# A change to a kernel

A Trainium2 kernel in raw Bass. Each change is traced through the code before it is run; then its result is given, and at the end why.

## The inputs

From the reference program:

~~~python
kernel_name = 'mk_adaln_ffn_d2_seqx_r8_7a10b1'
~~~

The reference program's inputs, by name, type and shape:

~~~text
x: float32 [128, 32, 128]
cond_8: float32 [128, 8]
L0_cond_W_base: float32 [128, 128]
L0_cond_b_base: float32 [128]
L0_cond_As: float32 [8, 16, 128]
L0_cond_Bs: float32 [8, 128, 16]
L0_ffn_weight: float32 [128, 128]
L0_ffn_gamma: float32 [128]
L0_ffn_beta: float32 [128]
L1_cond_skill_gate: float32 [8, 128, 512]
L1_cond_skill_up: float32 [8, 128, 512]
L1_cond_skill_down: float32 [8, 512, 128]
L1_cond_shared_gate: float32 [128, 512]
L1_cond_shared_up: float32 [128, 512]
L1_cond_shared_down: float32 [512, 128]
L1_ffn_w_gate: float32 [384, 128]
L1_ffn_w_up: float32 [384, 128]
L1_ffn_w_down: float32 [128, 384]
~~~

## The kernel

This version passes the check below. Parts that the changes do not touch are left out, as marked.

~~~python
from contextlib import ExitStack
import concourse.bass as bass
from concourse import mybir
F32 = mybir.dt.float32
F32R = mybir.dt.float32r
BF16 = mybir.dt.bfloat16
I32 = mybir.dt.int32
I16 = mybir.dt.int16
U16 = mybir.dt.uint16
U32 = mybir.dt.uint32
ALU = mybir.AluOpType
ACT = mybir.ActivationFunctionType
X = mybir.AxisListType.X
XY = mybir.AxisListType.XY
ADD, SUB, MUL = ALU.add, ALU.subtract, ALU.mult
T = 32
E = 8
PT = 16
NT = 30
WIDE = 6
NARROW = 14
NM = WIDE + NARROW
NSLOT = PT * NT
XR = 4
DW = 136
RM = 12582912.0
J0 = 2
WRING = 5
class Waits:
    def __init__(self, e):
        self.e, self.passed = e, {}
    def wait_ge(self, sem, n):
        if n > self.passed.get(sem.name, 0):
            self.e.wait_ge(sem, n)
            self.passed[sem.name] = n
def program(nc, x, cond, Wb, bb, As, Bs, fw, gamma, beta, sg, su, sd, hg, hu, hd, wg, wu, wd, out):
    ctx = ExitStack()
    with ctx:
        base = 16512
        off = [base]
        def at(name, shape, dt, o=None):
            n = 2 if dt in (BF16, I16, U16) else 4
            for d in shape[1:]:
                n *= d
            n = (n + 31) // 32 * 32
            if o is None:
                o = off[0]
                off[0] += n
            assert o + n <= 229344, (name, o + n)
            return nc.alloc_sbuf_tensor_at(name, shape, dt, offset=o)
        def sem(name):
            return ctx.enter_context(nc.semaphore(name))
        ps = ctx.enter_context(nc.psum_tensor("ps", [128, 4096], F32))
        bank = [ps[:, 512 * i:512 * i + 512] for i in range(8)]
        X1 = at("X1", [128, T, 128], F32)
        WT = at("WT", [128, 2, 2, 512], F32R, base)
        identF = at("identF", [128, 128], F32)
        WQ = at("WQ", [128, 9, 128], F32)
        S = at("S", [128, 192], F32)
# ... lines 60 to 64 left out
        WD = at("WD", [128, 2, E * 512], F32R)
        Wr = at("Wr", [128, 3, 2, 2, 512], F32R)
        RX = off[0]
        XT = at("XT", [128, 2, T, 128], F32R)
        C = at("C", [128, T * DW], F32)
        RH = off[0]
# ... lines 71 to 74 left out
        RQ = off[0]
        xg = at("xg", [128, XR, 2, PT * T], F32R)
        off[0] = RQ + 24576
        tern = at("tern", [128, 128], BF16)
        RS = off[0]
        SHh = [at(f"SHh{m}", [128, 512], F32R) for m in range(2)]
        SHl = [at(f"SHl{m}", [128, 512], F32R) for m in range(2)]
        SD = at("SD", [128, 2, 512], F32R)
        WFh = at("WFh", [128, 6, 128], F32R)
        WFl = at("WFl", [128, 6, 128], F32R)
        WFd = at("WFd", [128, 3, 128], F32)
        colI = at("colI", [1, NSLOT], I32)
        Wt = at("Wt", [128, NSLOT], F32)
# ... lines 88 to 95 left out
        xTh = at("xTh", [128, 3, 512], F32R)
# ... lines 97 to 108 left out
        ones = at("ones", [128, 128], F32)
        tri = at("tri", [128, 128], F32)
        ctr = at("ctr", [128, 128], F32)
        Pm = at("Pm", [128, NSLOT], F32)
        iof = at("iof", [128, NSLOT], F32)
        ioi = at("ioi", [128, NSLOT], I32)
        vint = at("vint", [128, NSLOT + 8], I32)
        vneg = at("vneg", [128, NSLOT], F32, off[0] - 4 * (NSLOT + 8))
        tmpQ = at("tmpQ", [128, NSLOT], F32, off[0] - 8 * NSLOT - 4 * 8)
        bcI = at("bcI", [128, 1], I32)
        bcF = at("bcF", [128, 1], F32)
        etF = at("etF", [1, 32], F32)
        ST = at("ST", [128, 2, 8], F32)
        KC = at("KC", [128, 8], F32)
# ... lines 123 to 125 left out
        WbTh = at("WbTh", [128, 128], F32R)
# ... lines 127 to 129 left out
        BT = at("BT", [128, 128], F32)
        w2T = at("w2T", [128, 128], F32)
        grow = at("grow", [1, 3, 128], F32)
        KS = at("KS", [128, 4, 2, 12], F32)
        RT = at("RT", [128, 8, 8], F32)
# ... lines 135 to 141 left out
        xnT = at("xnT", [128, T * 128], F32, RQ)
# ... lines 143 to 146 left out
        U = at("U", [128, 3, 4096], F32, R1 + 49152)
        G = at("G", [128, 3, 4096], F32, RH)
        tS = at("tS", [128, 4, 1024], F32, R1)
        U_i = at("U_i", [128, 3, 4096], I16, R1)
        UA = at("UA", [128, 12, 1024], I16, R1 + 16384)
# ... lines 152 to 155 left out
        xscr = nc.dram_tensor("xscr", (128, T * 128), F32, kind="Internal").ap()
        wscr = nc.dram_tensor("wscr", (E * 128, 2048), F32, kind="Internal").ap()
# ... lines 158 to 168 left out
        p_xt, p_wt, p_rows, p_hid, p_z, p_var, p_rst, p_route, p_w2 = (
            sem(n) for n in ("p_xt", "p_wt", "p_rows", "p_hid", "p_z", "p_var", "p_rst", "p_route", "p_w2"))
        a_exp, a_xh, a_wt, a_rows, a_sq, a_zg, a_beta, a_whi = (
            sem(n) for n in ("a_exp", "a_xh", "a_wt", "a_rows", "a_sq", "a_zg", "a_beta", "a_whi"))
        d_xl, d_wt, d_rows, d_hid, d_var, d_xn, d_mx1 = (
            sem(n) for n in ("d_xl", "d_wt", "d_rows", "d_hid", "d_var", "d_xn", "d_mx1"))
        d_rt, d_w2, d_hot, d_absw, d_place, d_parts, d_tern, d_ord, d_et = (
            sem(n) for n in ("d_rt", "d_w2", "d_hot", "d_absw", "d_place", "d_parts", "d_tern", "d_ord", "d_et"))
        k_tab, d_tab, p_tab, d_sel = sem("k_tab"), sem("d_tab"), sem("p_tab"), sem("d_sel")
        k_whi, k_wlo, k_rst = sem("k_whi"), sem("k_wlo"), sem("k_rst")
        d_col, p_max, d_top, d_inv = sem("d_col"), sem("p_max"), sem("d_top"), sem("d_inv")
        d_sc = sem("d_sc")
# ... lines 181 to 187 left out
        d_bits, k_zero, p_wf, a_wf, d_wf, d_mxc = (
            sem(n) for n in ("d_bits", "k_zero", "p_wf", "a_wf", "d_wf", "d_mxc"))
        a_ci, k_ci, k_xch, k_cf, k_xcl, d_xcl = (
            sem(n) for n in ("a_ci", "k_ci", "k_xch", "k_cf", "k_xcl", "d_xcl"))
# ... lines 192 to 197 left out
        QSC, XSC, XIV, XPQ = 1, 2, 3, 4
        GSC, GIV, GIX, GPQ, GPR, USC, UIV, UIX = range(5, 13)
        YSC, YIV, YIX, OUS, OUR, OSC, ORC, OIX = range(13, 21)
        RMC, ONE = S4[:, 36:37], S4[0:1, 40:41]
        A0, A1, AZ, AV, AR = (bank[0], bank[1]), bank[2], bank[3], bank[4], (bank[5], bank[7])
        BG, BU, BY, BX = (bank[0], bank[1]), (bank[2], bank[3]), (bank[4], bank[5]), (bank[6], bank[7])
        NG, NR, HK = 2 * E, 2 * E + 3, 4 * J0
        IOTA, PART, TRI0, IDENT, TRI, CTR, HALVES, MEAN, NONE, PLACES = 3, 4, 5, 6, 7, 8, 9, 10, 11, 12
        SPLITS = (0, 2, 2, 1, 2, 1, 2, 1, 1, 2, 3, 2)
        NP = sum(SPLITS[:9])
        LARGEST = {10: 0, 12: 1, 14: 2, 18: 3, 22: 4, 26: 5, 32: 6, 33: 7}
        WDS = {0: (0,), 1: (1, 2), 2: (3,), 3: (4, 5), 4: (6,), 5: (7,)}
        WTURN = (20, 22, 24)
        SPAN = {"": slice(0, 512), "a": slice(0, 256), "b": slice(256, 512)}
        def stored(k):
            return 16 * len(range(k, NG, WRING))
        WHY = "made from the slots' rows alone"
        def on_pool(m):
            return m < 4 or (HK <= m <= 29 and m % 2 == 0)
        def low_at(m):
            return (k_shl if on_pool(m) else d_shl), sum(on_pool(x) == on_pool(m) for x in range(m + 1))
        def c_there(j):
            return (a_ci, j + 1) if j < 3 else (k_ci, j - 2)
        def c_low_there(j):
            return (k_xcl, j // 2 - 1) if j in (5, 7) else (d_xcl, (1, 2, 3, 4, 5, 0, 6)[j])
        def cols(j):
            return slice(512 * j, 512 * j + 512)
        def wide_c(A):
            return A.rearrange("p (t b) -> p t b", t=4)
        def group(j):
            return C[:, 4 * DW * j:4 * DW * (j + 1)].rearrange("p (t b) -> p t b", t=4)[:, :, 0:128]
        def spot(r):
            return C[:, bass.ds(r, T, step=DW)]
        def place(n):
            return (n if n < HK else n + 2) % 4
        def half(q, h):
            return slice(256 * (q % 2) + 128 * h, 256 * (q % 2) + 128 * h + 128)
        TILES = [16, 17, 0, 18, 19, 1, 20, 21, 2, 22, 23, 3, 24, 25, 4, 26, 27, 5, 28, 29]
        def size(i):
            return 16 if TILES[i] < 16 else 12
        def pair(s):
            return s % 2
        def rows(A, s, b=0):
            return A[:, 2 * b:2 * b + 2, 0:T * size(s // 2)]
        def x_half(a, j):
            return XT[:, a, 4 * j:4 * j + 4, :].rearrange("p t b -> p (t b)")
        Sb = S4[:, 0:36]
        w9 = WQ[:, :, :].rearrange("p k (q i) -> p (k q) i", i=32)
        def wide(c):
            return c.rearrange("p (q a) -> p q a", a=1).broadcast_to([128, 36, 32])
        SX, IX, SU, IU, SG_, IG, SGQ, S2, I2, S3, I3, SXQ, SGR, TMP, MXC, MXG, MXU, MX2, MX3, RC = range(44, 64)
        GM, UM, G2M, OM = 66, 78, 90, 104
        def col(k):
            return S[:, k:k + 1]
        def slot(s):
            return ps[:, 1024 * s:1024 * s + 1024]
        def sloti(s):
            return slot(s).bitcast(I32)
        def pc(p):
            return slice(1024 * p, 1024 * p + 1024)
        HALF = {"": slice(0, 1024), "a": slice(0, 512), "b": slice(512, 1024)}
        ORDER = [(q, jp) for jp in range(4) for q in range(3)]
        PIECE = [4 * q + jp for q, jp in ORDER]
        POOLED = (1, 3, 5, 7, 8, 10)
# ... lines 262 to 266 left out
        PE_ORDER = "u0 u1 gt gsp u2 u3 u4 u5 u6 u7 u8 u9 u10 u11 ut usp".split()
        ACT_ORDER = ("e0 e1 q0 e2 s0 e3 s3 e4 s1 e5 e6 q2 e7 e8 s2 e9 s5 q6 s7 e10 e11 s6 q4 q9 s4 s10 s9 A8 s8 A7 q11 A3 s11 A2 "
                     "A6 A0 A10 A4 A5 A9 A1 Q0 Q1 Q2 Q3 Q4 Q5 Q6 Q7 Q8 Q9 Q10 A11 Q11").split()
        DVE_ORDER = ("gtop gsc r2 r1 y0 r0 r4 m0 r5 r3 r6 r7 m1 r9 y2 r8 r10 m2 r11 um m5 utop y6 usc m3 y4 y9 m6 m9 m4 m10 "
                     "y11 m11 m7 m8").split()
        POOL_ORDER = ("q7 q1 q3 t0 q10 t3 t1 y1 q5 y3 t2 t5 y5 t7 q8 t6 y7 t4 t9 t10 t8 y10 t11 y8 "
                      "v0 v1 v2 v3 v4 v5 v6 v7 v8 v9 v10 v11").split()
        OF = {0: 2, 2: 3, 4: 3, 6: 2, 9: 1, 11: 3}
        def nth(order, step):
            return sum(k[0] == step[0] and k[1:2].isdigit() for k in order[:order.index(step) + 1])
        TAKEN = [int(k[1:]) for k in POOL_ORDER if k[0] == "t" and int(k[1:]) in POOLED]
        def pooled_nth(step):
            return sum(k[0] == step[0] and int(k[1:]) in POOLED for k in POOL_ORDER[:POOL_ORDER.index(step) + 1] if k[1:].isdigit())
        def runs(j):
            kinds = [4 * q + j // 2 in POOLED for q in range(3)]
            cuts = [q for q in range(3) if q == 0 or kinds[q] != kinds[q - 1]] + [3]
            return [(a_, b_, kinds[a_]) for a_, b_ in zip(cuts, cuts[1:])]
        def part(j, a_, b_):
            return ps[:, 1536 * (j % 2):1536 * (j % 2) + 1536].bitcast(I32).rearrange("p (q n) -> p q n", q=3)[:, :, 128 * a_:128 * b_]
        PARTS = [(0, 1, 2, 3, 4), (0, 2, 4), (0, 2, 4)] + 5 * [(0, 4)]
        OPARTS = [sum(len(x) - 1 for x in PARTS[:j + 1]) for j in range(8)]
        def o_part(j, t):
            return (OPARTS[j - 1] if j else 0) + sum(x <= t for x in PARTS[j][:-1])
        def home(j, t):
            return bank[0 if (j, t // 2) == (7, 1) else 6 + j % 2]
        block = ctx.enter_context(nc.Block())
        @block.tensor
        def _(e):
            w = Waits(e)
            def turn(o_, i_):
                return e.transpose(o_, i_, identF[:, :])
            def mm(o_, l, r, start=True, stop=True):
                return e.matmul(o_, l, r, start=start, stop=stop, skip_group_check=True)
            def busy(k, B, w_, x_):
                for _ in range(k):
                    mm(B, w_, x_)
            def turn_max(k, B, src):
                w.wait_ge(d_col, k + 1)
                turn(B[0:1, 0:128], src).then_inc(p_max, 1)
            def spread_max(k, B):
                w.wait_ge(d_top, k + 1)
                mm(B[:, 128:129], ONE.broadcast_to([1, 128]), S4[0:1, 41 + k:42 + k]).then_inc(p_max, 1)
# ... lines 309 to 313 left out
            def hidden(i):
                b = i % 3
                w.wait_ge(a_xh, i + 1)
                w.wait_ge(d_wt, 1)
                if i >= 1:
                    w.wait_ge(d_hid, i)
                mm(A1, AsTh[:, :], xTh[:, b, :], True, False)
                mm(A1, AsTl[:, :], xTh[:, b, :], False, False)
                w.wait_ge(d_xl, i + 1)
                mm(A1, AsTh[:, :], xTl[:, b, :], False, True).then_inc(p_hid, 1)
            def turns(i):
                w.wait_ge(s_x[0 if i == 0 else (i + 2) // 2], 16)
                if i >= 2:
                    w.wait_ge(d_xl, i - 1)
                for t in range(4):
                    last = turn(A0[i % 2][:, 128 * t:128 * t + 128], X1[:, 4 * i + t, :])
                last.then_inc(p_xt, 1)
            for n in range(12):
# ... lines 332 to 389 left out
                if 0 <= i < 8:
# ... lines 391 to 393 left out
                    if i >= 1:
                        w.wait_ge(d_var, i)
                    for t in range(4):
                        last = mm(AV[:, t:t + 1], sq[:, i % 2, 128 * t:128 * t + 128], KC[:, 4:5])
                    last.then_inc(p_var, 1)
                i = n - 3
                if 0 <= i < 8:
                    w.wait_ge(k_rst, i + 1)
                    w.wait_ge(d_rows, 3)
                    if i >= 2:
                        w.wait_ge(d_xn, i - 1)
                    for t in range(4):
                        B = A0[1] if i == 7 and t >= 2 else AR[i % 2]
# ... lines 407 to 409 left out
                    last.then_inc(p_rst, 1)
            w.wait_ge(d_tab, 1)
            w.wait_ge(d_var, 8)
            mm(bank[4][0:1, 0:NSLOT], ones[:, 0:1], tmpQ[:, :]).then_inc(p_tab, 1)
            w.wait_ge(a_zg, 8)
            w.wait_ge(d_sel, 2)
            mm(bank[3][:, 0:NSLOT], ones[:, :], tmpP[:, :], True, False)
            mm(bank[3][:, 0:NSLOT], ones[:, :], iof[:, :], False, True).then_inc(p_tab, 1)
            busy(4, bank[2], WbTh[:, :], xTh[:, 0, :])
            turn_max(0, bank[6], S[:, 180:181])
            busy(1, bank[2], WbTh[:, :], xTh[:, 0, :])
            spread_max(0, bank[6])
            def shared_up(n):
                j, q, b = n // 4, n % 4, n % 2
                ws = slice(128 * q, 128 * q + 128)
                w.wait_ge(d_xt, j + 1)
                w.wait_ge(k_wlo, NR - 1)
                if n >= 2:
                    w.wait_ge(a_sg, n - 1)
                if n == 1:
                    w.wait_ge(d_tab, 3)
                mm(BG[b], SHh[0][:, ws], x_half(0, j), True, False)
                mm(BG[b], SHl[0][:, ws], x_half(0, j), False, False)
                mm(BG[b], SHh[0][:, ws], x_half(1, j), False, True).then_inc(p_sg, 1)
                if n >= 2:
                    w.wait_ge(d_sh, n - 1)
                mm(BU[b], SHh[1][:, ws], x_half(0, j), True, False)
                mm(BU[b], SHl[1][:, ws], x_half(0, j), False, False)
                mm(BU[b], SHh[1][:, ws], x_half(1, j), False, True).then_inc(p_su, 1)
            def shared_down(m):
                j, q = m // 4, m % 4
# ... lines 441 to 489 left out
            def down(s):
                i, h = divmod(s, 2)
                n = T * size(i)
                Z = BY[i % 2][:, 0:n]
# ... lines 494 to 613 left out
                busy(k, *wx)
            turn_max(5, bank[7], col(MX3))
            spread_max(5, bank[7])
            busy(8, *wx)
            w.wait_ge(a_wf, 3)
            for j in range(8):
                if j >= 2:
# ... lines 621 to 631 left out
        def _(e):
            w = Waits(e)
            def cp(o_, i_):
                return e.tensor_copy(o_, i_)
            def tt(o_, a, b, op):
                return e.tensor_tensor(o_, a, b, op)
            def ts(o_, a, s1, s2, op0, op1=ALU.bypass):
                return e.tensor_scalar(o_, a, s1, s2, op0, op1)
            def stt(o_, a, s, b, op0, op1):
                return e.scalar_tensor_tensor(out=o_, in0=a, scalar=s, in1=b, op0=op0, op1=op1)
            def red(o_, i_, op, absv=False):
                return e.tensor_reduce(o_, i_, X, op, apply_absolute_value=absv)
            def low(o_, a, hi):
                return tt(o_, a, hi.bitcast(F32), SUB)
            def top(k, B):
                w.wait_ge(p_max, 2 * k + 1)
                red(S4[0:1, 41 + k:42 + k], B[0:1, 0:128], ALU.max).then_inc(d_top, 1)
            routed = 0
            def step(ins):
                nonlocal routed
                ins.then_inc(d_rt, 1)
                routed += 1
                return routed
# ... lines 655 to 670 left out
            def narrow(i):
                b = i % 3
                w.wait_ge(a_xh, i + 1)
                if i >= 3:
                    w.wait_ge(p_z, i - 2)
                low(xTl[:, b, :], A0[i % 2], xTh[:, b, :]).then_inc(d_xl, 1)
            def hidden(i):
                w.wait_ge(p_hid, i + 1)
                w.wait_ge(d_w2, 2)
                if i >= 2:
                    w.wait_ge(p_z, i - 1)
                tt(hs[:, i % 2, :].rearrange("p (t b) -> p t b", t=4), A1.rearrange("p (t b) -> p t b", t=4),
                   w2T[:, :].rearrange("p (a b) -> p a b", a=1).broadcast_to([128, 4, 128]), MUL).then_inc(d_hid, 1)
            def scaled(i):
                if 0 <= i < 8:
                    for h in "ab" if i == 7 else ("",):
                        w.wait_ge(p_rst, i + 1 + (h == "b"))
                        w.wait_ge(a_zg, i + 1)
                        tt(xnT[:, cols(i)][:, SPAN[h]], (A0[1] if h == "b" else AR[i % 2])[:, SPAN[h]], xnT[:, cols(i)][:, SPAN[h]], MUL).then_inc(d_xn, 1)
            def after(*counts):
                w.wait_ge(d_rt, max(counts))
            KA, KB = KS[:, 3, 0, 4:12], KS[:, 3, 1, 4:12]
            for n in range(12):
# ... lines 694 to 763 left out
                if n == 7:
                    w.wait_ge(k_const, PART)
                    cp(bcF[:, :], bcI[:, :]).then_inc(d_place, 1)
                    after(n_tmp)
                    n_tmp = step(ts(tmpP[:, :], iof[:, :], S[:, 42:43], None, ALU.is_equal))
                    after(n_tmp)
                    stt(Pm[:, :], iof[:, :], S[:, 43:44], tmpP[:, :], ALU.is_equal, ADD).then_inc(d_place, 1)
                if n == 8:
                    w.wait_ge(d_parts, 1)
                    n_ = step(tt(tsc[:, :], tpos[:, :], fwr[:, :], MUL))
                    w.wait_ge(d_rt, n_)
                    red(S[:, 47:48], tsc[:, :], ADD).then_inc(d_parts, 1)
                    w.wait_ge(d_place, 2)
                    ts(tmpP[:, :], iof[:, :], S[:, 42:43], S[:, 38:39], ALU.is_equal, MUL).then_inc(d_sel, 1)
                if n == 9:
                    w.wait_ge(d_sel, 1)
                    after(n_et)
                    ts(iof[:, :], iof[:, :], S[:, 43:44], S[:, 39:40], ALU.is_equal, MUL).then_inc(d_sel, 1)
                    w.wait_ge(p_route, 3)
                    cp(ordI[:, :], bank[6][0:1, 0:NSLOT]).then_inc(d_ord, 1)
                if n == 10:
                    w.wait_ge(k_tab, 1)
                    stt(tmpQ[:, :], vneg[:, :], bcF[:, :], Pm[:, :], ADD, MUL).then_inc(d_tab, 1)
                if 2 <= n and n - 1 < 8:
                    hidden(n - 1)
                if n == 2:
                    w.wait_ge(a_rows, 2)
                    w.wait_ge(d_rows, 1)
                    tt(KC[:, 6:7], KC[:, 5:6], S[:, 8:9], MUL).then_inc(d_rows, 1)
                    w.wait_ge(p_route, 1)
                    step(cp(S[:, 72:80], bank[6][:, 0:8]))
                    n_all = step(cp(S[:, 80:88], bank[6][:, 8:16]))
                    n_ = step(ts(S[:, 88:96], bank[6][:, 8:16], 1.0 / 16, 15.0 / 32, MUL, ADD))
                    w.wait_ge(s_fw, 16)
                    red(S[:, 10:11], fwr[:, :], ADD, True).then_inc(d_absw, 1)
                    w.wait_ge(d_rt, n_)
                    n_c = step(ts(S[:, 88:96], S[:, 88:96], RM, RM, ADD, SUB))
                    w.wait_ge(d_rt, n_c)
                    n_ = step(stt(S[:, 96:104], S[:, 88:96], 16.0, S[:, 80:88], MUL, SUB))
                    w.wait_ge(d_rt, n_)
                    n_ = step(ts(S[:, 96:104], S[:, 96:104], 0.25, -0.375, MUL, ADD))
                i = n - 4
                if 0 <= i < 8:
                    for h in "ab" if i == 7 else ("",):
                        w.wait_ge(a_beta, i + 1 + (h == "b"))
                        m = 183 if h == "b" else 184 + i
                        red(S[:, m:m + 1], xnT[:, cols(i)][:, SPAN[h]], ALU.max, True).then_inc(d_mx1, 1)
                i = n - 2
                if 0 <= i < 8:
                    w.wait_ge(p_var, i + 1)
                    if i >= 2:
                        w.wait_ge(k_rst, i - 1)
                    ts(ST[:, i % 2, 0:4], AV[:, 0:4], 1.0, 1e-5, MUL, ADD).then_inc(d_var, 1)
                scaled(n - 3)
                if n == 4:
                    w.wait_ge(p_route, 2)
                    n_ = step(ts(S[:, 44:45], bank[6][:, 16:17], 0.7 / 16384, None, MUL))
                    n_4 = step(tt(etC[:, 0:16, :], iof[0:1, 0:16].rearrange("p (t a) -> p t a", a=1).broadcast_to([1, 16, 7]),
# ... lines 822 to 839 left out
                if n == 7:
# ... lines 841 to 843 left out
                    after(n_)
                    red(S[:, 46:47], tsc[:, :], ADD).then_inc(d_parts, 1)
                if n == 8:
                    after(n_5, n_7)
# ... lines 848 to 853 left out
                    after(n_et)
                    step(ts(etI[:, 0, 0:NT + 1], etF[:, 0:NT + 1], 512.0, None, MUL))
                    ts(etI[:, 1, 0:NT], etF[:, 0:NT], 128.0, None, MUL).then_inc(d_et, 1)
                if n == 10:
                    w.wait_ge(p_route, 4)
                    n_ = step(ts(S[:, 140:141], bank[6][:, 18:19], 1.0, None, ALU.max))
                    cp(tern[:, :], bank[6][:, 384:512]).then_inc(d_tern, 1)
                    after(n_)
                    n_ = step(e.reciprocal(S[:, 141:142], S[:, 140:141]))
                    after(n_)
                    n_alpha = step(tt(S[:, 142:143], S[:, 141:142], bank[6][:, 19:20], MUL))
            w.wait_ge(d_mx1, 9)
            red(S[:, 180:181], S[:, 183:192], ALU.max).then_inc(d_col, 1)
            top(0, bank[6])
            w.wait_ge(p_tab, 1)
            tt(colI[:, :], bank[4][0:1, 0:NSLOT], vneg[0:1, :], SUB).then_inc(d_tab, 1)
            w.wait_ge(p_max, 2)
            n_ = step(ts(S[:, 182:183], bank[6][:, 128:129], 1e-8, 1.0 / 127, ALU.max, MUL))
            w.wait_ge(d_rt, n_)
            e.reciprocal(S[:, 183:184], S[:, 182:183]).then_inc(d_inv, 1)
            w.wait_ge(d_rt, n_alpha)
            ts(S[:, 180:181], S[:, 182:183], S[:, 142:143], None, MUL).then_inc(d_sc, 1)
            def shared_hidden(n):
                w.wait_ge(p_su, n + 1)
                w.wait_ge(a_sg, n + 1)
                if 4 <= n < HK:
                    w.wait_ge(*low_at(n - 4))
                if n >= HK + 4:
                    w.wait_ge(*low_at(n - 4))
                tt(HbS[:, place(n), :], Gb[:, n % 2, :], BU[n % 2], MUL).then_inc(d_sh, 1)
            def shared_low(m):
                w.wait_ge(a_shh, m + 1)
                low(Hl[:, m % 4, :], HbS[:, place(m), :], Hh[:, m % 4, :]).then_inc(d_shl, 1)
            for j in range(12):
                if j < 8:
                    w.wait_ge(a_q, j + 1)
                    ts(qT[:, cols(j)], xnT[:, cols(j)], RM, None, SUB).then_inc(d_q, 1)
                if 1 <= j < 9:
                    xj = X1w[:, cols(j - 1)]
                    w.wait_ge(p_q, j)
                    w.wait_ge(d_sc, QSC)
                    stt(xj, bank[5 + (j - 1) % 3], S[:, 180:181], xj, MUL, ADD).then_inc(d_x1, 1)
                if 2 <= j < 10:
                    i = j - 2
                    w.wait_ge(a_xt, i + 1)
                    if i >= 2:
                        w.wait_ge(k_wlo, min(NG - 1 + i, NR))
                    low(x_half(1, i), bank[5 + i % 3], x_half(0, i)).then_inc(d_xt, 1)
                if j == 0:
                    w.wait_ge(p_tab, 2)
                    cp(Wt[:, :], bank[3][:, 0:NSLOT]).then_inc(d_tab, 1)
                n = j - 3
                if 0 <= n < HK:
                    if n == 0:
# ... lines 908 to 912 left out
            w.wait_ge(s_wq, 48)
            e.tensor_reduce(Sb, w9, X, ALU.max, apply_absolute_value=True).then_inc(d_bits, 1)
            w.wait_ge(d_bits, 1)
            ts(Sb, Sb, 1.0 / 7.0, 1e-12, MUL, ALU.max).then_inc(d_bits, 1)
            w.wait_ge(d_bits, 2)
            e.reciprocal(S[:, 104:140], Sb).then_inc(d_bits, 1)
            w.wait_ge(d_bits, 3)
            tt(w9, w9, wide(S[:, 104:140]), MUL).then_inc(d_bits, 1)
            w.wait_ge(d_bits, 4)
            ts(WQ[:, :, :], WQ[:, :, :], RM, RM, ADD, SUB).then_inc(d_bits, 1)
            w.wait_ge(d_et, 1)
            tiles = e.value_load(etI[0:1, 0, NT:NT + 1], min_val=0, max_val=NT * 512)
            def hidden_of(s):
                w.wait_ge(p_eu, s + 1)
                if s:
                    w.wait_ge(d_ehl, s)
                w.wait_ge(a_eg, s + 1)
                tt(rows(HbS, s), rows(Gb, s), ps[:, 1024:2048].rearrange("p (u n) -> p u n", u=2)[:, :, 0:T * size(s // 2)], MUL).then_inc(d_eh, 1)
            def low_of(s):
                w.wait_ge(a_ehh, s + 1)
                low(rows(Hl, s, pair(s)), rows(HbS, s), rows(Hh, s, pair(s))).then_inc(d_ehl, 1)
            def places(i, h):
                n = size(i) - 8 if h else 8
                t = PT * TILES[i] + 8 * h
                w.wait_ge(d_tab, 3)
                return nc.values_load_multi_w_load_instructions(
                    colI[0:1, t:t + n], engines=(mybir.EngineType.DVE,), min_val=0, max_val=DW - 1, skip_runtime_bounds_check_because=WHY)[1]
            def scatter(i, h, at_):
                n = size(i) // 2
                t = PT * TILES[i] + n * h
                w.wait_ge(p_ed, 2 * i + 2)
                w.wait_ge(s_zero, 16)
                w.wait_ge(a_sy, J0)
                if i or h:
                    w.wait_ge(d_ey, 2 * i + h)
                for s in range(n):
                    c = spot(at_[n * h + s])
                    last = stt(c, BY[i % 2][:, T * (n * h + s):T * (n * h + s) + T], Wt[:, t + s:t + s + 1], c, MUL, ADD)
                last.then_inc(d_ey, 1)
# ... lines 952 to 1001 left out
            for n in range(HK, 34):
                if HK + 2 <= n < 32:
                    shared_hidden(n)
                if HK + 1 < n <= 32 and not on_pool(n - 1):
                    shared_low(n - 1)
                if n == 16:
                    w.wait_ge(d_bits, 5)
                    tt(w9, w9, wide(Sb), MUL).then_inc(d_bits, 1)
                if n >= HK + 2:
                    j, q = (n - 2) // 4, (n - 2) % 4
# ... lines 1012 to 1015 left out
                if n in WTURN[:2]:
                    g_ = WTURN.index(n)
                    w.wait_ge(a_wf, g_ + 1)
                    low(WFl[:, 3 * g_:3 * g_ + 3, :].rearrange("p k c -> p (k c)"), BX[0][:, 0:384],
                        WFh[:, 3 * g_:3 * g_ + 3, :].rearrange("p k c -> p (k c)")).then_inc(d_wf, 1)
                if n in LARGEST:
                    j = LARGEST[n]
                    w.wait_ge(*((d_sy, j - 1) if j >= J0 else (d_ey, 2 * NM)))
                    e.tensor_reduce(S[:, 184 + j:185 + j], group(j), XY, ALU.max, apply_absolute_value=True).then_inc(d_mxc, 1)
            w.wait_ge(d_mxc, 8)
            red(col(TMP), S[:, 184:192], ALU.max).then_inc(d_col, 1)
            top(1, bank[7])
            w.wait_ge(p_max, 4)
            ts(col(SX), bank[7][:, 128:129], 1.0 / 32767, 1e-12, MUL, ALU.max).then_inc(d_sc, 1)
            w.wait_ge(d_sc, XSC)
            e.reciprocal(col(IX), col(SX)).then_inc(d_sc, 1)
            ts(col(SXQ), col(SX), 1.0 / 32767, None, MUL).then_inc(d_sc, 1)
            def c_low(j):
                w.wait_ge(*c_there(j))
                w.wait_ge(k_xch, j + 1)
                low(XCl[:, cols(j)], C_i[:, cols(j)], XCh[:, cols(j)]).then_inc(d_xcl, 1)
            def largest(k, D, m, there):
                p = PIECE[k]
                w.wait_ge(there, k + 1)
                return red(S[:, m + p:m + p + 1], D[:, pc(p)], ALU.max, True)
            def scale(sc, iv, mx, k):
                w.wait_ge(d_sc, XPQ)
                ts(col(sc), mx, col(SXQ), 1e-12, MUL, ALU.max).then_inc(d_sc, 1)
                w.wait_ge(d_sc, k)
                e.reciprocal(col(iv), col(sc)).then_inc(d_sc, 1)
                w.wait_ge(d_sc, k + 1)
                tt(col(iv), col(iv), col(SX), MUL).then_inc(d_sc, 1)
# ... lines 1048 to 1060 left out
            for step_ in DVE_ORDER:
# ... lines 1062 to 1085 left out
                else:
# ... lines 1087 to 1089 left out
                    else:
                        w.wait_ge(d_y, nth(DVE_ORDER, f"y{p}"))
                    red(S[:, G2M + p:G2M + p + 1], (Gi if p in POOLED else Gf)[:, pc(p)], ALU.max, True).then_inc(d_my, 1)
            w.wait_ge(d_my, 12)
            red(col(MX2), S[:, G2M:G2M + 12], ALU.max).then_inc(d_col, 1)
            top(4, bank[7])
            w.wait_ge(p_max, 10)
            w.wait_ge(d_sc, GPR)
            ts(col(S2), bank[7][:, 128:129], col(SGR), 1e-12, MUL, ALU.max).then_inc(d_sc, 1)
            w.wait_ge(d_sc, YSC)
            e.reciprocal(col(I2), col(S2)).then_inc(d_sc, 1)
            w.wait_ge(d_sc, YIV)
            ts(col(I2), col(I2), col(SGQ), None, MUL).then_inc(d_sc, 1)
            w.wait_ge(d_sc, USC)
            tt(col(I3), col(S2), col(SU), MUL).then_inc(d_sc, 1)
            w.wait_ge(d_sc, OUS)
            ts(col(SGR), col(I3), 1.0 / 32767, None, MUL).then_inc(d_sc, 1)
            def product(p, h, m):
                w.wait_ge(a_yq, p + 1 + (h != "a"))
                return e.tensor_tensor_reduce(
                    out=unread[:, p % 2, HALF[h]], in0=sloti(p % 3)[:, HALF[h]], in1=UA[:, p, HALF[h]], scale=1.0, scalar=0.0,
                    op0=MUL, op1=ALU.max, accum_out=S[:, m:m + 1])
# ... lines 1112 to 1118 left out
            w.wait_ge(d_o, 13)
            red(col(MX3), S[:, OM - 1:OM + 12], ALU.max).then_inc(d_col, 1)
            top(5, bank[7])
            w.wait_ge(p_max, 12)
            w.wait_ge(d_sc, OUR)
            ts(col(S3), bank[7][:, 128:129], col(SGR), 1e-12, MUL, ALU.max).then_inc(d_sc, 1)
            w.wait_ge(d_sc, OSC)
            e.reciprocal(col(RC), col(S3)).then_inc(d_sc, 1)
            w.wait_ge(d_sc, ORC)
            tt(col(I3), col(I3), col(RC), MUL).then_inc(d_sc, 1)
            for n in range(10):
                if n < 8:
# ... lines 1131 to 1145 left out
        def _(e):
            w = Waits(e)
            def do(o_, i_, func=ACT.Copy, **kw):
                return e.activation(o_, i_, func, **kw)
# ... lines 1150 to 1158 left out
            def down_high(k):
                w.wait_ge(s_wd[k], 16)
                do(WD[:, 0, cols(k)], wdr[:, k, :]).then_inc(a_wdh, 1)
# ... lines 1162 to 1201 left out
            def shared_gelu(n):
                w.wait_ge(p_sg, n + 1)
                if n >= 2:
                    w.wait_ge(d_sh, n - 1)
                do(Gb[:, n % 2, :], BG[n % 2], ACT.Gelu_apprx_tanh).then_inc(a_sg, 1)
            def shared_high(m):
                w.wait_ge(d_sh, m + 1)
                if 4 <= m < HK or m >= HK + 4:
                    w.wait_ge(p_sd, m - 3)
                do(Hh[:, m % 4, :], HbS[:, place(m), :]).then_inc(a_shh, 1)
            def shared_sum(m):
                w.wait_ge(p_sd, m + 1)
                w.wait_ge(s_zero, 16)
                do(group(m // 4), wide_c(BY[0])).then_inc(a_sy, 1)
            def round_xn(j):
                w.wait_ge(d_inv, 1)
                do(xnT[:, cols(j)], xnT[:, cols(j)], ACT.Identity, scale=S[:, 183:184], bias=RMC).then_inc(a_q, 1)
            round_xn(0)
            round_xn(1)
            for j in range(12):
                if j < 6:
                    round_xn(j + 2)
                if 1 <= j < 9:
                    i = j - 1
                    w.wait_ge(p_x1t, i + 1)
                    do(x_half(0, i), bank[5 + i % 3]).then_inc(a_xt, 1)
# ... lines 1228 to 1241 left out
            def gelu_of(s):
                w.wait_ge(p_eg, s + 1)
                w.wait_ge(*((d_eh, s) if s else (d_sh, HK)))
                do(rows(Gb, s), ps[:, 0:1024].rearrange("p (u n) -> p u n", u=2)[:, :, 0:T * size(s // 2)], ACT.Gelu_apprx_tanh).then_inc(a_eg, 1)
            def high_of(s):
                w.wait_ge(d_eh, s + 1)
                w.wait_ge(*((p_ed, s - 1) if s >= 2 else (p_sd, 2 * s + 6)))
                do(rows(Hh, s, pair(s)), rows(HbS, s)).then_inc(a_ehh, 1)
            def down_weights(i):
                at_ = nc.values_load_multi_w_load_instructions(
                    etI[0:1, 0, TILES[i]:TILES[i] + 1], engines=(mybir.EngineType.Activation,), min_val=0, max_val=7 * 512,
                    skip_runtime_bounds_check_because=WHY)[1][0]
                if i < 2:
                    w.wait_ge(p_x1t, 4 * i + 4)
                    w.wait_ge(s_xs[i], 64)
                    w.wait_ge(a_wdh, E)
                    w.wait_ge(k_wdl, E)
                else:
                    w.wait_ge(p_ed, 2 * i - 2)
                do(WT[:, i % 2, :, :], WD[:, :, bass.ds(at_, 512)]).then_inc(a_wt2, 1)
# ... lines 1262 to 1304 left out
                    do(to.rearrange("p k c -> p (k c)"), BX[0][:, 0:384]).then_inc(a_wf, 1)
            do(S[:, 11:12], S[:, 13:14], ACT.Sigmoid)
            w.wait_ge(d_sc, XIV)
            for j in range(3):
                do(wide_c(C_i[:, cols(j)]), group(j), ACT.Identity, scale=col(IX)).then_inc(a_ci, 1)
            for k in range(11):
                w.wait_ge(p_g, k + 1)
# ... lines 1312 to 1315 left out
            for step in ACT_ORDER:
# ... lines 1317 to 1320 left out
                elif kind == "q":
                    before = {0: (a_g, 11), 2: (a_g, 13), 9: (a_u, 12)}
                    after = {4: 2, 6: 0, 11: 4}
                    w.wait_ge(d_sc, GIX)
                    w.wait_ge(*(before[p] if p in before else (d_y, nth(DVE_ORDER, f"y{after[p]}"))))
                    do(sloti(OF[p]), Gf[:, pc(p)], ACT.Identity, scale=col(IG)).then_inc(a_gq, 1)
                elif kind == "s":
# ... lines 1328 to 1353 left out
        def _(e):
            w = Waits(e)
            def ts(o_, a, s1, s2, op0=MUL, op1=ADD):
                return e.tensor_scalar(o_, a, s1, s2, op0, op1)
            def low(o_, a, hi):
                return e.tensor_tensor(o_, a, hi.bitcast(F32), SUB)
# ... lines 1360 to 1376 left out
            for n in range(12):
                i = n - 2
                if 0 <= i < 8:
                    w.wait_ge(d_var, i + 1)
                    w.wait_ge(k_const, HALVES)
                    if i >= 2:
                        w.wait_ge(p_rst, i - 1)
                    e.tensor_tensor(ST[:, i % 2, 4:8], ST[:, i % 2, 0:4], KC[:, 0:4], ALU.pow).then_inc(k_rst, 1)
                if n == 0:
                    w.wait_ge(k_const, PLACES)
                    ts(vneg[:, :], vint[:, 0:NSLOT], -1.0, 0.0).then_inc(k_tab, 1)
                for _ in range(SPLITS[n]):
                    hi, lo = ((wst[:, split % WRING, 0, :], wst[:, split % WRING, 1, :]) if split < NG else
# ... lines 1390 to 1400 left out
            def down_low(k):
                w.wait_ge(a_wdh, k + 1)
                low(WD[:, 1, cols(k)], wdr[:, k, :], WD[:, 0, cols(k)]).then_inc(k_wdl, 1)
            w.wait_ge(k_wlo, NR)
            w.wait_ge(d_tab, 3)
            w.wait_ge(p_tab, 2)
            e.memset(C[:, 0:8 * DW], 0.0).then_inc(k_zero, 1)
            def shared_low(m):
                w.wait_ge(a_shh, m + 1)
                low(Hl[:, m % 4, :], HbS[:, place(m), :], Hh[:, m % 4, :]).then_inc(k_shl, 1)
# ... lines 1411 to 1439 left out
                    shared_low(m)
            w.wait_ge(d_sc, XIV)
            for j in range(8):
                if j >= 3:
                    ts(wide_c(C_i[:, cols(j)]), group(j), col(IX), 0.0).then_inc(k_ci, 1)
                ts(wide_c(XCh[:, cols(j)]), group(j), col(IX), 0.0).then_inc(k_xch, 1)
                if j in (5, 7):
                    w.wait_ge(k_ci, j - 2)
                    w.wait_ge(k_xch, j + 1)
                    ts(group(j), wide_c(C_i[:, cols(j)]), 1.0, 0.0).then_inc(k_cf, 1)
                    w.wait_ge(k_cf, j // 2 - 1)
                    low(wide_c(XCl[:, cols(j)]), group(j), wide_c(XCh[:, cols(j)])).then_inc(k_xcl, 1)
            w.wait_ge(d_xcl, 6)
            e.memset(t32[:, :, :], 0)
# ... lines 1454 to 1489 left out
            def input_part(k):
                a_, b_ = ((0, 4), (4, 8), (8, 16), (16, 24), (24, 32))[k]
                e.dma_start(X1[:, a_:b_, :], x[:, a_:b_, :]).then_inc(s_x[k], 16)
# ... lines 1493 to 1496 left out
            def staged(n):
                if n < NG:
                    e.dma_start(stg[:, n % 8, :], (sg, su)[n % 2][n // 2]).then_inc(s_stg[n % 8], 16)
                elif n < NR - 1:
                    e.dma_start(stg[:, n % 8, :], (hg, hu)[n - NG]).then_inc(s_stg[n % 8], 16)
                else:
                    e.dma_start(stg[:, n % 8, :].rearrange("p (c h) -> p c h", c=4),
                                hd.rearrange("(c p) h -> p c h", p=128)).then_inc(s_stg[n % 8], 16)
# ... lines 1505 to 1524 left out
            def load_tile(i, done):
                w.wait_ge(d_et, 1)
                row = e.value_load(etI[0:1, 1, TILES[i]:TILES[i] + 1], min_val=0, max_val=7 * 128)
                for k in range(WRING):
                    w.wait_ge(s_wst[k], stored(k))
                if i in (0, 1):
                    w.wait_ge(k_wdl, 4 * i + 4)
                if i >= 3:
                    w.wait_ge(p_eu, 2 * i - 4)
                e.dma_start(Wr[:, i % 3, :, :, :].bitcast(F32).rearrange("p m a h -> p (m a h)"),
                            wscr[bass.ds(row, 128), :]).then_inc(done, 16)
# ... lines 1536 to 1564 left out
_INS = ['x', 'cond_8', 'L0_cond_W_base', 'L0_cond_b_base', 'L0_cond_As', 'L0_cond_Bs', 'L0_ffn_weight', 'L0_ffn_gamma',
        'L0_ffn_beta', 'L1_cond_skill_gate', 'L1_cond_skill_up', 'L1_cond_skill_down', 'L1_cond_shared_gate',
        'L1_cond_shared_up', 'L1_cond_shared_down', 'L1_ffn_w_gate', 'L1_ffn_w_up', 'L1_ffn_w_down']
def kernel(**inputs):
# ... lines 1569 to 1574 left out
    for name in _INS:
        a = _np.ascontiguousarray(inputs[name])
        arrays[f"in_{name}_dram"] = a
        args.append(nc.dram_tensor(f"in_{name}_dram", a.shape, _mybir.dt.from_np(a.dtype), kind="ExternalInput").ap())
    args.append(nc.dram_tensor("out_0_dram", (128, 32, 128), _mybir.dt.float32, kind="ExternalOutput").ap())
# ... lines 1580 to 1583 left out
~~~

## The check

Each version is built for the chip and then run in the instruction-level simulator with its race detector on. The run must end, and the outputs must be finite and agree with the reference within bounds. A version can fail by a data race, a semaphore race, a deadlock, NaN or inf, wrong values, a read of memory that it has not written, or a refusal by the build. The simulator fills memory that was never written with NaN and refuses most reads of bytes that still belong to an earlier tile. The race detector takes semaphore waits and drains, with what follows from them, as order. Queue order serves between TensorE's matmuls and transposes, except in the row-tile case below; on another engine it does not order a compute instruction's write after an earlier compute instruction's read, whatever the distance. It also counts as data races, when nothing orders them, two engines on one PSUM bank and 32-partition quadrant, reads included; two matmuls from different row tiles of one tiling mode into one bank and quadrant; and two Pool instructions in which different Q7 cores both read or both write the same 16 partitions, the cores being counted from each operand's start partition. A wait on an engine's compute instruction covers its earlier compute instructions. Most reads of SBUF or PSUM bytes last written under another tensor's name are refused, padding included.

## Change 1, to the kernel above

~~~diff
--- before.py
+++ after.py
@@ -174,7 +174,7 @@
             sem(n) for n in ("d_xl", "d_wt", "d_rows", "d_hid", "d_var", "d_xn", "d_mx1"))
         d_rt, d_w2, d_hot, d_absw, d_place, d_parts, d_tern, d_ord, d_et = (
             sem(n) for n in ("d_rt", "d_w2", "d_hot", "d_absw", "d_place", "d_parts", "d_tern", "d_ord", "d_et"))
-        k_tab, d_tab, p_tab, d_sel = sem("k_tab"), sem("d_tab"), sem("p_tab"), sem("d_sel")
+        k_tab, d_tab, p_tab, d_sel, a_tab = sem("k_tab"), sem("d_tab"), sem("p_tab"), sem("d_sel"), sem("a_tab")
         k_whi, k_wlo, k_rst = sem("k_whi"), sem("k_wlo"), sem("k_rst")
         d_col, p_max, d_top, d_inv = sem("d_col"), sem("p_max"), sem("d_top"), sem("d_inv")
         d_sc = sem("d_sc")
@@ -217,7 +217,7 @@
         def low_at(m):
             return (k_shl if on_pool(m) else d_shl), sum(on_pool(x) == on_pool(m) for x in range(m + 1))
         def c_there(j):
-            return (a_ci, j + 1) if j < 3 else (k_ci, j - 2)
+            return (a_ci, j + 1) if j < 5 else (k_ci, j - 4)
         def c_low_there(j):
             return (k_xcl, j // 2 - 1) if j in (5, 7) else (d_xcl, (1, 2, 3, 4, 5, 0, 6)[j])
         def cols(j):
@@ -414,11 +414,10 @@
             w.wait_ge(a_zg, 8)
             w.wait_ge(d_sel, 2)
             mm(bank[3][:, 0:NSLOT], ones[:, :], tmpP[:, :], True, False)
+            turn_max(0, bank[5], S[:, 180:181])
+            busy(1, bank[2], WbTh[:, :], xTh[:, 0, :])
+            spread_max(0, bank[5])
             mm(bank[3][:, 0:NSLOT], ones[:, :], iof[:, :], False, True).then_inc(p_tab, 1)
-            busy(4, bank[2], WbTh[:, :], xTh[:, 0, :])
-            turn_max(0, bank[6], S[:, 180:181])
-            busy(1, bank[2], WbTh[:, :], xTh[:, 0, :])
-            spread_max(0, bank[6])
             def shared_up(n):
                 j, q, b = n // 4, n % 4, n % 2
                 ws = slice(128 * q, 128 * q + 128)
@@ -427,7 +426,8 @@
                 if n >= 2:
                     w.wait_ge(a_sg, n - 1)
                 if n == 1:
-                    w.wait_ge(d_tab, 3)
+                    w.wait_ge(d_tab, 2)
+                    w.wait_ge(a_tab, 1)
                 mm(BG[b], SHh[0][:, ws], x_half(0, j), True, False)
                 mm(BG[b], SHl[0][:, ws], x_half(0, j), False, False)
                 mm(BG[b], SHh[0][:, ws], x_half(1, j), False, True).then_inc(p_sg, 1)
@@ -614,7 +614,9 @@
                 busy(k, *wx)
             turn_max(5, bank[7], col(MX3))
             spread_max(5, bank[7])
-            busy(8, *wx)
+            busy(4, *wx)
+            for k in range(16):
+                mm(bank[6][:, 0:128], WFh[:, k % 6, :], WFh[:, 0, :])
             w.wait_ge(a_wf, 3)
             for j in range(8):
                 if j >= 2:
@@ -687,6 +689,18 @@
                         w.wait_ge(p_rst, i + 1 + (h == "b"))
                         w.wait_ge(a_zg, i + 1)
                         tt(xnT[:, cols(i)][:, SPAN[h]], (A0[1] if h == "b" else AR[i % 2])[:, SPAN[h]], xnT[:, cols(i)][:, SPAN[h]], MUL).then_inc(d_xn, 1)
+            def largest_xn(i):
+                if 0 <= i < 8:
+                    for h in "ab" if i == 7 else ("",):
+                        w.wait_ge(a_beta, i + 1 + (h == "b"))
+                        m = 183 if h == "b" else 184 + i
+                        red(S[:, m:m + 1], xnT[:, cols(i)][:, SPAN[h]], ALU.max, True).then_inc(d_mx1, 1)
+            def variance(i):
+                if 0 <= i < 8:
+                    w.wait_ge(p_var, i + 1)
+                    if i >= 2:
+                        w.wait_ge(k_rst, i - 1)
+                    ts(ST[:, i % 2, 0:4], AV[:, 0:4], 1.0, 1e-5, MUL, ADD).then_inc(d_var, 1)
             def after(*counts):
                 w.wait_ge(d_rt, max(counts))
             KA, KB = KS[:, 3, 0, 4:12], KS[:, 3, 1, 4:12]
@@ -781,9 +795,6 @@
                     ts(iof[:, :], iof[:, :], S[:, 43:44], S[:, 39:40], ALU.is_equal, MUL).then_inc(d_sel, 1)
                     w.wait_ge(p_route, 3)
                     cp(ordI[:, :], bank[6][0:1, 0:NSLOT]).then_inc(d_ord, 1)
-                if n == 10:
-                    w.wait_ge(k_tab, 1)
-                    stt(tmpQ[:, :], vneg[:, :], bcF[:, :], Pm[:, :], ADD, MUL).then_inc(d_tab, 1)
                 if 2 <= n and n - 1 < 8:
                     hidden(n - 1)
                 if n == 2:
@@ -802,19 +813,17 @@
                     n_ = step(stt(S[:, 96:104], S[:, 88:96], 16.0, S[:, 80:88], MUL, SUB))
                     w.wait_ge(d_rt, n_)
                     n_ = step(ts(S[:, 96:104], S[:, 96:104], 0.25, -0.375, MUL, ADD))
-                i = n - 4
-                if 0 <= i < 8:
-                    for h in "ab" if i == 7 else ("",):
-                        w.wait_ge(a_beta, i + 1 + (h == "b"))
-                        m = 183 if h == "b" else 184 + i
-                        red(S[:, m:m + 1], xnT[:, cols(i)][:, SPAN[h]], ALU.max, True).then_inc(d_mx1, 1)
-                i = n - 2
-                if 0 <= i < 8:
-                    w.wait_ge(p_var, i + 1)
-                    if i >= 2:
-                        w.wait_ge(k_rst, i - 1)
-                    ts(ST[:, i % 2, 0:4], AV[:, 0:4], 1.0, 1e-5, MUL, ADD).then_inc(d_var, 1)
-                scaled(n - 3)
+                if n < 8:
+                    largest_xn(n - 4)
+                    variance(n - 2)
+                    scaled(n - 3)
+                else:
+                    variance(n - 2)
+                    if n == 9:
+                        w.wait_ge(k_tab, 1)
+                        stt(tmpQ[:, :], vneg[:, :], bcF[:, :], Pm[:, :], ADD, MUL).then_inc(d_tab, 1)
+                    scaled(n - 3)
+                    largest_xn(n - 4)
                 if n == 4:
                     w.wait_ge(p_route, 2)
                     n_ = step(ts(S[:, 44:45], bank[6][:, 16:17], 0.7 / 16384, None, MUL))
@@ -854,25 +863,24 @@
                     after(n_et)
                     step(ts(etI[:, 0, 0:NT + 1], etF[:, 0:NT + 1], 512.0, None, MUL))
                     ts(etI[:, 1, 0:NT], etF[:, 0:NT], 128.0, None, MUL).then_inc(d_et, 1)
-                if n == 10:
-                    w.wait_ge(p_route, 4)
-                    n_ = step(ts(S[:, 140:141], bank[6][:, 18:19], 1.0, None, ALU.max))
-                    cp(tern[:, :], bank[6][:, 384:512]).then_inc(d_tern, 1)
-                    after(n_)
-                    n_ = step(e.reciprocal(S[:, 141:142], S[:, 140:141]))
-                    after(n_)
-                    n_alpha = step(tt(S[:, 142:143], S[:, 141:142], bank[6][:, 19:20], MUL))
             w.wait_ge(d_mx1, 9)
             red(S[:, 180:181], S[:, 183:192], ALU.max).then_inc(d_col, 1)
-            top(0, bank[6])
-            w.wait_ge(p_tab, 1)
-            tt(colI[:, :], bank[4][0:1, 0:NSLOT], vneg[0:1, :], SUB).then_inc(d_tab, 1)
+            w.wait_ge(p_route, 4)
+            n_ = step(ts(S[:, 140:141], bank[6][:, 18:19], 1.0, None, ALU.max))
+            cp(tern[:, :], bank[6][:, 384:512]).then_inc(d_tern, 1)
+            top(0, bank[5])
+            after(n_)
+            n_ = step(e.reciprocal(S[:, 141:142], S[:, 140:141]))
+            after(n_)
+            n_alpha = step(tt(S[:, 142:143], S[:, 141:142], bank[6][:, 19:20], MUL))
             w.wait_ge(p_max, 2)
-            n_ = step(ts(S[:, 182:183], bank[6][:, 128:129], 1e-8, 1.0 / 127, ALU.max, MUL))
+            n_ = step(ts(S[:, 182:183], bank[5][:, 128:129], 1e-8, 1.0 / 127, ALU.max, MUL))
             w.wait_ge(d_rt, n_)
             e.reciprocal(S[:, 183:184], S[:, 182:183]).then_inc(d_inv, 1)
             w.wait_ge(d_rt, n_alpha)
             ts(S[:, 180:181], S[:, 182:183], S[:, 142:143], None, MUL).then_inc(d_sc, 1)
+            w.wait_ge(p_tab, 1)
+            tt(colI[:, :], bank[4][0:1, 0:NSLOT], vneg[0:1, :], SUB).then_inc(d_tab, 1)
             def shared_hidden(n):
                 w.wait_ge(p_su, n + 1)
                 w.wait_ge(a_sg, n + 1)
@@ -899,9 +907,6 @@
                     if i >= 2:
                         w.wait_ge(k_wlo, min(NG - 1 + i, NR))
                     low(x_half(1, i), bank[5 + i % 3], x_half(0, i)).then_inc(d_xt, 1)
-                if j == 0:
-                    w.wait_ge(p_tab, 2)
-                    cp(Wt[:, :], bank[3][:, 0:NSLOT]).then_inc(d_tab, 1)
                 n = j - 3
                 if 0 <= n < HK:
                     if n == 0:
@@ -916,10 +921,6 @@
             ts(Sb, Sb, 1.0 / 7.0, 1e-12, MUL, ALU.max).then_inc(d_bits, 1)
             w.wait_ge(d_bits, 2)
             e.reciprocal(S[:, 104:140], Sb).then_inc(d_bits, 1)
-            w.wait_ge(d_bits, 3)
-            tt(w9, w9, wide(S[:, 104:140]), MUL).then_inc(d_bits, 1)
-            w.wait_ge(d_bits, 4)
-            ts(WQ[:, :, :], WQ[:, :, :], RM, RM, ADD, SUB).then_inc(d_bits, 1)
             w.wait_ge(d_et, 1)
             tiles = e.value_load(etI[0:1, 0, NT:NT + 1], min_val=0, max_val=NT * 512)
             def hidden_of(s):
@@ -934,7 +935,8 @@
             def places(i, h):
                 n = size(i) - 8 if h else 8
                 t = PT * TILES[i] + 8 * h
-                w.wait_ge(d_tab, 3)
+                w.wait_ge(d_tab, 2)
+                w.wait_ge(a_tab, 1)
                 return nc.values_load_multi_w_load_instructions(
                     colI[0:1, t:t + n], engines=(mybir.EngineType.DVE,), min_val=0, max_val=DW - 1, skip_runtime_bounds_check_because=WHY)[1]
             def scatter(i, h, at_):
@@ -1004,6 +1006,12 @@
                     shared_hidden(n)
                 if HK + 1 < n <= 32 and not on_pool(n - 1):
                     shared_low(n - 1)
+                if n == 12:
+                    w.wait_ge(d_bits, 3)
+                    tt(w9, w9, wide(S[:, 104:140]), MUL).then_inc(d_bits, 1)
+                if n == 14:
+                    w.wait_ge(d_bits, 4)
+                    ts(WQ[:, :, :], WQ[:, :, :], RM, RM, ADD, SUB).then_inc(d_bits, 1)
                 if n == 16:
                     w.wait_ge(d_bits, 5)
                     tt(w9, w9, wide(Sb), MUL).then_inc(d_bits, 1)
@@ -1101,7 +1109,7 @@
             w.wait_ge(d_sc, YIV)
             ts(col(I2), col(I2), col(SGQ), None, MUL).then_inc(d_sc, 1)
             w.wait_ge(d_sc, USC)
-            tt(col(I3), col(S2), col(SU), MUL).then_inc(d_sc, 1)
+            ts(col(I3), col(S2), col(SU), None, MUL).then_inc(d_sc, 1)
             w.wait_ge(d_sc, OUS)
             ts(col(SGR), col(I3), 1.0 / 32767, None, MUL).then_inc(d_sc, 1)
             def product(p, h, m):
@@ -1221,6 +1229,9 @@
             for j in range(12):
                 if j < 6:
                     round_xn(j + 2)
+                if j == 1:
+                    w.wait_ge(p_tab, 2)
+                    do(Wt[:, :], bank[3][:, 0:NSLOT]).then_inc(a_tab, 1)
                 if 1 <= j < 9:
                     i = j - 1
                     w.wait_ge(p_x1t, i + 1)
@@ -1305,7 +1316,7 @@
                     do(to.rearrange("p k c -> p (k c)"), BX[0][:, 0:384]).then_inc(a_wf, 1)
             do(S[:, 11:12], S[:, 13:14], ACT.Sigmoid)
             w.wait_ge(d_sc, XIV)
-            for j in range(3):
+            for j in range(5):
                 do(wide_c(C_i[:, cols(j)]), group(j), ACT.Identity, scale=col(IX)).then_inc(a_ci, 1)
             for k in range(11):
                 w.wait_ge(p_g, k + 1)
@@ -1402,7 +1413,7 @@
                 w.wait_ge(a_wdh, k + 1)
                 low(WD[:, 1, cols(k)], wdr[:, k, :], WD[:, 0, cols(k)]).then_inc(k_wdl, 1)
             w.wait_ge(k_wlo, NR)
-            w.wait_ge(d_tab, 3)
+            w.wait_ge(d_tab, 2)
             w.wait_ge(p_tab, 2)
             e.memset(C[:, 0:8 * DW], 0.0).then_inc(k_zero, 1)
             def shared_low(m):
@@ -1440,11 +1451,11 @@
                     shared_low(m)
             w.wait_ge(d_sc, XIV)
             for j in range(8):
-                if j >= 3:
+                if j >= 5:
                     ts(wide_c(C_i[:, cols(j)]), group(j), col(IX), 0.0).then_inc(k_ci, 1)
                 ts(wide_c(XCh[:, cols(j)]), group(j), col(IX), 0.0).then_inc(k_xch, 1)
                 if j in (5, 7):
-                    w.wait_ge(k_ci, j - 2)
+                    w.wait_ge(k_ci, j - 4)
                     w.wait_ge(k_xch, j + 1)
                     ts(group(j), wide_c(C_i[:, cols(j)]), 1.0, 0.0).then_inc(k_cf, 1)
                     w.wait_ge(k_cf, j // 2 - 1)
~~~

### Trace

1. The diff, in order.
 - New semaphore `a_tab`.
 - `c_there`: ACT makes j < 5; Pool counts `j - 4`.
 - PE table section: the first max moves from bank 6 to bank 5, between the two bank 3 matmuls; four `busy` go.
 - `shared_up(1)`: `d_tab` 3 becomes `d_tab` 2 plus `a_tab` 1.
 - PE tail: 4 `busy` and 16 matmuls `WFh` to bank 6.
 - DVE: `largest_xn` and `variance` become functions, with a new order for n >= 8; the `tmpQ` write moves from n = 10 to 9.
 - DVE: the `p_route` 4 block and `colI` move after the loop; `Wt` leaves DVE; two `WQ` steps move to n = 12 and 14.
 - `places`: new waits. `col(I3)`: `tt` becomes `ts`.
 - ACT: `Wt` copy at j = 1; five `C_i` groups.
 - Pool: memset waits `d_tab` 2; `C_i` for j >= 5, waits `j - 4`.

2. `c_there`. ACT increments `a_ci` for j = 0..4, giving 1..5, equal to `j + 1`. Pool increments `k_ci` at j = 5, 6, 7, giving 1, 2, 3, equal to `j - 4`. Pool's own waits ask 1 at j = 5 and 3 at j = 7. Pool rewrites `group(j)` in place only for 5 and 7, which ACT does not read. Could `memset(t32)` overtake ACT's writes of `C_i` groups 3 and 4? It waits `d_xcl` 6; the DVE lows are j = 0, 1, 2, 3, 4, 6, and `c_low(4)` waits `a_ci` 5, so those writes are finished. Could ACT write `C_i` groups 3 and 4 before Pool's older reads of those bytes are over? ACT waits `d_sc` XIV, which follows `d_mxc` 8, hence all shared sums, hence PE's use of every Pool low. The counts agree.

3. PE table section. Bank 3 is opened by `tmpP` with start, then bank 5 gets the transpose and the column, bank 2 one `busy`, then bank 3 `iof` with start False. Does a start in bank 5 or 2 clear bank 3's bits? The Trainium skill's PSUM page says a first matmul clears only its own 2 KiB bank in the quadrants written, so the sum survives.
 Bank 5 was `AR[0]`, last read by `scaled(6)` at DVE n = 9. `turn_max(0)` waits `d_col` 1, a later DVE instruction, which covers it. Transpose raises `p_max` 1; `top(0, bank[5])` reads and raises `d_top` 1; `spread_max` waits that and raises `p_max` 2; DVE then reads column 128. PE and DVE alternate on bank 5. PE's next bank 5 product (its lines are left out) consumes `qT`, made later on DVE.

4. Is there a cycle, since `p_tab` 2 now follows `d_col` and `d_top`? DVE through `d_col` waits `d_mx1` 9, needing PE's loop, which is finished by then. `p_tab` 1 needs `d_tab` 1 (DVE n = 9) and `d_var` 8 (n = 9, just before it). DVE then needs `p_route` 4 (raised in left-out PE lines), `p_max` 1, `p_max` 2, `p_tab` 1: PE gives all without `p_tab` 2. ACT's `Wt` needs `p_tab` 2, which comes after `p_max` 2. No cycle.

5. What did `p_max` 2 formerly guarantee? It came after the `iof` matmul; now it does not. So `d_inv`, `round_xn`, `colI` and `qT` groups 0 and 1 may run while PE still reads `ones` and `iof`. Do their bytes meet? `xnT` is at `RQ`, was live all through the early phase, and is only updated in place. `colI` has its own allocation in the persistent list. `qT`'s address is left out; 16384 to 24576 past `RQ` is exactly the gap between `xnT` and `tern`, though the printed lines do not prove it. `qT(2)` follows `p_q` 1, a later PE instruction. No printed line shows an overlap.

6. DVE loop. For n >= 8: n = 8 does `variance(6)`, `scaled(5)`, `largest_xn(4)`; n = 9 `variance(7)`, `tmpQ`, `scaled(6)`, `largest_xn(5)`; n = 11 `largest_xn(7)` twice. `d_mx1` reaches 7 + 2 = 9. `d_var` order and `k_rst` waits are kept. `tmpQ` reads `Pm` and `bcF`: `d_place` 2 was waited at n = 8. It reads `vneg` after `k_tab` 1. It lies on `ioi`'s bytes; `iof` was made before the loop.

7. After the loop. S[:, 140:141], 141 and 142 are chained by `after(n_)`; the `d_rt` wait for S[:, 182] is larger than `n_alpha`, so skipping that one is sound. S[:, 183] is rewritten after the red over 183:192: `p_max` 2 comes through `d_col`, so the read is over. S[:, 180] is rewritten after PE's transpose, by `p_max`. Bank 6 is read for 18, 19 and `tern` while PE writes banks 5, 2, 3: different banks. PE's later bank 6 product needs later `qT`. `colI` reads bank 4 after `p_tab` 1; `shared_down` (left out) writes bank 4 using hidden values made after `colI` on DVE.

8. `Wt` on ACT. ACT may read PSUM and write fp32 to SBUF. It reads bank 3 after `p_tab` 2. The next printed bank 3 writer is `BU[1]` in `shared_up(1)`, which waits `a_tab` 1 first. `scatter` reads `Wt` with `at_` from `places`, which waits `a_tab` 1. `d_tab` now ends at 2; every printed wait asks at most 2.

9. Pool memset of C. `d_tab` 3 formerly implied DVE's `a_q` 1. Now `d_tab` 2 covers `colI` with its read of `vneg`, and `a_beta` 9 through `d_mx1`; `p_tab` 2 covers PE's `ones` and `iof`; `k_wlo` NR covers weight staging. The old `Wt` copy read only PSUM. Round_xn touches `xnT` and its scale and bias columns alone. Nothing needed is lost.

10. `WQ`. S[:, 104:140] is written at `d_bits` 3, used at n = 12 and kept; no printed line writes 104:140 before then. Steps 4, 5, 6 fall at n = 12, 14, 16, each with its wait; the final count is at the same n = 16, before WTURN 20.

11. PE tail. 16 matmuls read `WFh[:, k % 6]` before `a_wf` 3. Are all six blocks written? DVE waited `a_wf` 2 at n = 22, and `turn_max(5)` waits a far later `d_col`. ACT's third `BX[0]` read precedes its `a_ci` groups, which reach PE through the products. DVE is not at bank 6 then. `G` begins at `RH` and `WFh` sits beyond `RS`; what else may cover `WFh` depends on left-out addresses. Bank 6 is restarted by the first output product. The results are unread.

12. `col(I3)` by `ts` uses a `[P, 1]` pointer scalar, legal on DVE; `SU` and `S2` are ready by the same waits, and `d_sc` counts stay.

13. Weighing: no fault follows from the printed lines. The riskiest new access is ACT's read of bank 3 into `Wt`, closed by `w.wait_ge(p_tab, 2)` before and `w.wait_ge(a_tab, 1)` at both users. Remaining doubt: left-out addresses of `qT` and the late overlays near `WFh`. The forecast is a pass.

Verdict before the run: it passes the check (chance of passing: 82 in 100).

### Result

The version passed the check. It also gave the right result on a Trainium2 chip.

## Why change 1 passed

A near version failed with a data race:

~~~text
PsumBankConflict: PSUM bank conflict (core 0): PE WRITE(ps) and the earlier DVE READ(ps) both use PSUM bank 6, partitions 0-31, and nothing orders them: the earlier instruction is DVE instruction #126 and engine PE is only synchronized with DVE instructions through #124.
Prior Instruction I-2606 : DVE TensorCopy out=[dt.bfloat16@tern_67_set:[[128, 128], [1, 128]]] in=[dt.float32@ps_set+3456:[[4096, 128], [1, 128]]]  update:S[d_tern]++1
[cut]
~~~

From that version to this one:

~~~diff
--- before.py
+++ after.py
@@ -415,7 +415,7 @@
             w.wait_ge(d_sel, 2)
             mm(bank[3][:, 0:NSLOT], ones[:, :], tmpP[:, :], True, False)
-            turn_max(0, bank[6], S[:, 180:181])
+            turn_max(0, bank[5], S[:, 180:181])
             busy(1, bank[2], WbTh[:, :], xTh[:, 0, :])
-            spread_max(0, bank[6])
+            spread_max(0, bank[5])
             mm(bank[3][:, 0:NSLOT], ones[:, :], iof[:, :], False, True).then_inc(p_tab, 1)
             def shared_up(n):
@@ -869,5 +869,5 @@
             n_ = step(ts(S[:, 140:141], bank[6][:, 18:19], 1.0, None, ALU.max))
             cp(tern[:, :], bank[6][:, 384:512]).then_inc(d_tern, 1)
-            top(0, bank[6])
+            top(0, bank[5])
             after(n_)
             n_ = step(e.reciprocal(S[:, 141:142], S[:, 140:141]))
@@ -875,5 +875,5 @@
             n_alpha = step(tt(S[:, 142:143], S[:, 141:142], bank[6][:, 19:20], MUL))
             w.wait_ge(p_max, 2)
-            n_ = step(ts(S[:, 182:183], bank[6][:, 128:129], 1e-8, 1.0 / 127, ALU.max, MUL))
+            n_ = step(ts(S[:, 182:183], bank[5][:, 128:129], 1e-8, 1.0 / 127, ALU.max, MUL))
             w.wait_ge(d_rt, n_)
             e.reciprocal(S[:, 183:184], S[:, 182:183]).then_inc(d_inv, 1)
~~~

The tightest place is bank 6. Before change 1, the block after `w.wait_ge(p_route, 4)` stood at n = 10, ahead of `red(S[:, 180:181], ...).then_inc(d_col, 1)`. `turn_max` waits `d_col` 1, so that wait also covered the bank 6 reads.

The change places those reads after the `d_col` increment. PE's transpose may now run beside `cp(tern[:, :], bank[6][:, 384:512])`. In the near version it wrote `bank[6]`. The message names that DVE copy as #126, with PE synchronized only through #124. Counting back over the `ts`, #124 is likely the `d_col` reduction. The PE write is `turn_max`'s transpose: the repair takes only two PE writes off bank 6, and the other, in `spread_max`, waits `d_top` 1, issued after the copy.

The deciding line is `turn_max(0, bank[5], S[:, 180:181])`, with `top`, `spread_max` and the `ts` moved alike. Bank 5's last earlier DVE read is `scaled(6)` at n = 9, before `d_col`, so the old wait suffices there.

The rule is in the stated check and the Trainium skill's PSUM page: two engines on one bank and 32-partition quadrant collide, disjoint columns included. The transpose's columns 0 to 127 and `tern`'s 384 to 511 therefore gave no protection.

The trace in hindsight. The forecast was right. Step 7 decided it with "different banks", and step 3 gave bank 5's last reader, `scaled(6)` at n = 9, covered by `d_col`. No step that decides the verdict is false. Step 1 errs in one detail: `colI` already stood after the loop, and the change only moves it behind the scale computation. Step 13 names the `Wt` read of bank 3 as riskiest; the near version broke at bank 6 instead, a place step 7 had already closed. Steps 3, 4, 5, 7 and 11 lean on left-out lines: bank 5's next product, the `p_route` 4 increment, the address of `qT`, the bank 4 writer, the overlays near `WFh`. The pass settles those doubts for the simulator's check; the chip's right result is a separate run.

To carry over. When PSUM reads are moved past the increment that another engine's next write to that bank waits on, check that the write goes to another bank or quadrant, or waits on something that covers those reads, such as a later compute instruction of their engine; different columns of one bank and quadrant do not help.
